# A change to a kernel

A Trainium2 kernel in raw Bass. Each change is traced through the code before it is run; then its result is given, and at the end why.

## The inputs

The reference program's inputs, by name, type and shape:

~~~text
x: float32 [32, 128, 128]
ctx_1024: float32 [32, 77, 128]
L0_attn_Wq: float32 [1024, 128]
L0_attn_Wk: float32 [1024, 128]
L0_attn_Wv: float32 [1024, 128]
L0_attn_Wg: float32 [8, 128]
L0_attn_bg: float32 [8]
L0_attn_Wdl: float32 [96, 128]
L0_attn_Lparam: float32 [8, 12]
L0_attn_Wo: float32 [128, 1024]
L0_attn_ln_g: float32 [128]
L0_attn_ln_b: float32 [128]
L0_xattn_Wq: float32 [128, 128]
L0_xattn_bq: float32 [128]
L0_xattn_Wk: float32 [128, 128]
L0_xattn_bk: float32 [128]
L0_xattn_Wv: float32 [128, 128]
L0_xattn_bv: float32 [128]
L0_xattn_Wo: float32 [128, 128]
L0_xattn_bo: float32 [128]
L0_ffn_norm_weight: float32 [128]
L0_ffn_gate_w: float32 [8, 128]
L0_ffn_w1: float32 [8, 256, 128]
L0_ffn_b1: float32 [8, 256]
L0_ffn_w2: float32 [8, 128, 256]
L0_ffn_b2: float32 [8, 128]
L1_attn_Wqkv: float32 [384, 128]
L1_attn_Wout: float32 [128, 128]
L1_attn_Wpos: float32 [16, 4]
L1_attn_coeffs: float32 [4, 101]
L1_xattn_ln_gamma: float32 [128]
L1_xattn_ln_beta: float32 [128]
L1_xattn_w_q: float32 [128, 1024]
L1_xattn_w_kv: float32 [128, 2048]
L1_xattn_w_out: float32 [1024, 128]
L1_xattn_b_out: float32 [128]
L1_xattn_gate: float32 [1]
L1_ffn_router_w: float32 [16, 128]
L1_ffn_gate_up_proj: float32 [16, 128, 256]
L1_ffn_down_proj: float32 [16, 128, 128]
L1_ffn_shared_gate_w: float32 [512, 128]
L1_ffn_shared_up_w: float32 [512, 128]
L1_ffn_shared_down_w: float32 [128, 512]
~~~

## The kernel

This version passes the check below. Parts that the changes do not touch are left out, as marked.

~~~python
from contextlib import ExitStack
import numpy as np
import concourse.bass as bass
from concourse import mybir
F32 = mybir.dt.float32
BF16 = mybir.dt.bfloat16
U32 = mybir.dt.uint32
ALU = mybir.AluOpType
ACT = mybir.ActivationFunctionType
AX = mybir.AxisListType
P = 128
BATCH = 32
T = 128
D = 128
M = 77
G = 4
GROUPS = BATCH // G
GT = G * T
GM = G * M
# ... lines 20 to 39 left out
class Core:
# ... lines 41 to 45 left out
        self.ident = self.sbuf("ident", [P, P])
# ... lines 47 to 50 left out
        self.bank = ctx.enter_context(nc.psum_tensor("bank", [P, 8, 512], F32))
    def sbuf(self, name, shape, dtype=F32):
        return self.ctx.enter_context(self.nc.sbuf_tensor(name, shape, dtype))
    def semaphore(self, name):
# ... lines 55 to 75 left out
class Moments:
    def __init__(self, core, sbuf, name, eps=LN_EPS):
        self.core, self.nc, self.eps = core, core.nc, eps
        self.stats = sbuf(name + "_stats", [P, G, 6])
        self.moments = sbuf(name + "_moments", [P, G, 2])
        self.variance = sbuf(name + "_variance", [P, G])
        self.rstd = sbuf(name + "_rstd", [P, G])
        self.moments_ready = core.semaphore(name + "_moments_ready")
        self.variance_ready = core.semaphore(name + "_variance_ready")
        self.rstd_ready = core.semaphore(name + "_rstd_ready")
# ... lines 86 to 108 left out
class Norm(Moments):
    def __init__(self, core, sbuf, name):
        super().__init__(core, sbuf, name)
        self.xn = sbuf(name + "_xn", [P, G, D])
        self.xnT = sbuf(name + "_xnT", [P, GT])
        self.xn_ready = core.semaphore(name + "_xn_ready")
        self.flipped = core.semaphore(name + "_flipped")
        self.xnT_ready = core.semaphore(name + "_xnT_ready")
    def source(self, i):
# ... lines 118 to 132 left out
        self.core, self.loads, self.landed, self.count = core, [], {}, {}
    def load(self, stage, name, shape, source, dtype=F32):
        if stage not in self.landed:
            self.landed[stage] = self.core.ctx.enter_context(self.core.nc.semaphore(f"{stage}_weights_landed"))
            self.count[stage] = 0
        tile = self.core.sbuf(name, shape, dtype)
        self.loads.append((stage, tile, source))
        self.count[stage] += 16
        return tile
    def start_loads(self, sp, wanted):
        for stage, tile, source in self.loads:
# ... lines 144 to 147 left out
TB = P // LEVELS
NB = T // TB
# ... lines 150 to 177 left out
def stage1(nc, core, w, scratch):
    with ExitStack() as local:
        core.local = local
        def sbuf(name, shape, dtype=F32):
            return local.enter_context(nc.sbuf_tensor(name, shape, dtype))
# ... lines 183 to 186 left out
        qT = sbuf("s1_qT", [P, G * NB, H1, TB])
# ... lines 188 to 197 left out
        xnT = sbuf("s1_xnT", [P, GT])
# ... lines 199 to 204 left out
        xnT_ready = core.semaphore("s1_xnT_ready")
# ... lines 206 to 210 left out
        exp_ready = core.semaphore("s1_exp_ready")
# ... lines 212 to 227 left out
        x_ready = core.semaphore("s1_x_ready")
# ... lines 229 to 231 left out
        bank = core.bank
        LOGDECAY, LEVEL, SCORE, WORK = 0, 2, 4, 6
        PROJ = H1 + 2 * G
# ... lines 235 to 249 left out
        def keep(copy, k):
            source = bank[:, LOGDECAY + k % 2, :]
# ... lines 252 to 255 left out
        with nc.Block() as block:
# ... lines 257 to 343 left out
            def _(dve):
# ... lines 345 to 367 left out
                def turn(i, more):
# ... lines 369 to 372 left out
                    for n in range(G):
# ... lines 374 to 385 left out
                        for j in range(2):
                            dve.wait_ge(weight_ready, at(i, 2 * G, 2 * n + j + 1))
                            dve.wait_ge(score_done, at(i, 2 * G, 2 * n + j + 1))
                            nc.vector.tensor_tensor(
# ... lines 390 to 392 left out
                                ALU.mult).then_inc(aT_ready, 1)
# ... lines 394 to 406 left out
                    dve.wait_ge(x_ready, at(i, 1, 0))
# ... lines 408 to 417 left out
            def _(pe):
                def small_projections(i):
                    pe.wait_ge(ln.xnT_ready, at(i, 1, 1))
# ... lines 421 to 424 left out
                def project(i, banks):
                    for k in banks:
                        if k < 2:
                            pe.wait_ge(decay_ready, at(i, 2 * G, k - 1))
                        else:
                            pe.wait_ge(kept_by_vector if k % 2 else kept_by_scalar, at(i, PROJ // 2, k // 2))
# ... lines 431 to 457 left out
                def scores_of(i, n):
                    pe.wait_ge(xnT_ready, at(i, 1, 1))
# ... lines 460 to 472 left out
                def turn(i, more):
                    level_of(i, 0)
                    pe.wait_ge(kept_by_scalar, at(i, PROJ // 2, PROJ // 2))
                    pe.wait_ge(kept_by_vector, at(i, PROJ // 2, PROJ // 2))
# ... lines 477 to 499 left out
H = 16
HU = 8
U = G * H // HU
QUADS = 2 * U
SCORE, FLIP, WORK = 0, 4, 6
NORM_FLIP = U - 2
class Softmax:
    def __init__(self, core, sbuf, name, keys, bias=None, shares=False):
        self.core, self.nc, self.keys, self.bias, self.shares = core, core.nc, keys, bias, shares
        self.p = sbuf(name + "_p", [P, 2, HU, keys])
# ... lines 510 to 515 left out
        self.exp_ready = core.semaphore(name + "_exp_ready")
        self.p_flipped = core.semaphore(name + "_p_flipped")
        self.pT_ready = core.semaphore(name + "_pT_ready")
        self.weighed = core.semaphore(name + "_weighed")
# ... lines 520 to 525 left out
    def lower_by_vector(self, dve, i, u):
# ... lines 527 to 531 left out
        scores = self.core.bank[:, first:first + 2, 0:4 * self.keys].rearrange("p g (j m) -> p g j m", m=self.keys)
        dve.wait_ge(self.scored, at(i, U, u + 1))
        dve.wait_ge(self.p_flipped, at(i, QUADS, max(2 * u - 2, 0)))
        if self.bias is None:
# ... lines 536 to 538 left out
            nc.vector.tensor_tensor(p4, scores, peak.rearrange("p (g j) -> p g j", j=4).unsqueeze(3).to_broadcast(
                [P, 2, 4, self.keys]), ALU.subtract).then_inc(self.lowered, 1)
        else:
            h = HU * (u % 2)
            nc.vector.tensor_tensor(p.rearrange("p h m -> p (h m)"), scores.rearrange("p g j m -> p (g j m)"),
                                    self.bias[:, h:h + HU, :].rearrange("p h m -> p (h m)"),
                                    ALU.add).then_inc(self.biased, 1)
# ... lines 546 to 548 left out
            nc.vector.tensor_tensor(p, p, peak.unsqueeze(2).to_broadcast([P, HU, self.keys]),
                                    ALU.subtract).then_inc(self.lowered, 1)
    def banks_read(self):
        return self.lowered if self.bias is None else self.biased
    def exp_by_scalar(self, act, i, u):
        p = self.p[:, u % 2, :, :]
        act.wait_ge(self.lowered, at(i, U, u + 1))
        self.nc.scalar.activation(p, p, ACT.Exp).then_inc(self.exp_ready, 1)
    def share_by_vector(self, dve, i, u):
        nc = self.nc
        p = self.p[:, u % 2, :, :]
        dve.wait_ge(self.exp_ready, at(i, U, u + 1))
        nc.vector.tensor_reduce(self.total[:, u % 2, :], p, AX.X, ALU.add).then_inc(self.total_ready, 1)
# ... lines 562 to 564 left out
        nc.vector.tensor_tensor(p, p, self.inverse[:, u % 2, :].unsqueeze(2).to_broadcast([P, HU, self.keys]),
                                ALU.mult).then_inc(self.share_ready, 1)
    def flip_by_tensor(self, pe, i, u, norm=None):
        nc = self.nc
        pe.wait_ge(self.share_ready if self.shares else self.exp_ready, at(i, U, u + 1))
        for q in (2 * u, 2 * u + 1):
            pe.wait_ge(self.pT_ready, at(i, QUADS, max(q - 1, 0)))
            if norm is not None and q == 2 * NORM_FLIP:
                pe.wait_ge(norm.xnT_ready, at(i + 1, 1, 1))
            for j in range(4):
                last = nc.tensor.transpose(self.core.bank[0:self.keys, FLIP + q % 2, j * T:(j + 1) * T],
                                           self.p[:, u % 2, 4 * (q % 2) + j, :], self.core.ident[:, :])
            last.then_inc(self.p_flipped, 1)
    def pT_by_scalar(self, act, i, u):
        act.wait_ge(self.weighed, at(i, U, max(u - 1, 0)))
        for q in (2 * u, 2 * u + 1):
            h = 4 * (q % 2)
            act.wait_ge(self.p_flipped, at(i, QUADS, q + 1))
            self.nc.scalar.copy(self.pT[0:self.keys, u % 2, h:h + 4, :].rearrange("m h t -> m (h t)"),
                                self.core.bank[0:self.keys, FLIP + q % 2, :]).then_inc(self.pT_ready, 1)
DH = D // H
LANES = 4
LANE = P // LANES
STEP = LANE + DH
def narrow_constants():
    row = np.arange(P)[:, None] % LANE // DH
    return (row == np.arange(LANES)[None, :]).astype(np.float32)
def narrow_weights(w, a, s):
    t = {}
    for name in ("q", "k", "v", "o"):
        t[name] = w.load(s, f"w_{s}_{name}", [P, D], a[f"{s}_w{name}T"])
# ... lines 596 to 602 stand in the diff
def narrow_attention(nc, core, w, s, t, ctxT_dram=None, bias=None):
    cross = ctxT_dram is not None
    keys = M if cross else T
    scale = float(DH) ** -0.5
    with ExitStack() as local:
        core.local = local
        def sbuf(name, shape, dtype=F32):
            return local.enter_context(nc.sbuf_tensor(name, shape, dtype))
        stats = sbuf(s + "_stats", [P, G, 6])
# ... lines 612 to 617 stand in the diff
        qT = sbuf(s + "_qT", [P, GT])
        kT = sbuf(s + "_kT", [P, G, keys])
        own = sbuf(s + "_own", [P, 2, LANES, keys])
        p = sbuf(s + "_p", [P, 2, H, keys])
        peak = sbuf(s + "_peak", [P, 2, H])
        pT = sbuf(s + "_pT", [P, 2, H, T])
        v = sbuf(s + "_v", [P, G, LANES, LANES * STEP])
        ones = sbuf(s + "_ones", [P, LANES * STEP])
# ... lines 626 to 631 stand in the diff
        bq_ready = sem(s + "_bq_ready")
        stats_ready = sem(s + "_stats_ready")
# ... lines 634 to 657 stand in the diff
        out_done = sem(s + "_out_done")
        x_biased = sem(s + "_x_biased")
# ... lines 660 to 687 stand in the diff
                                            kT[:, b % G, :].unsqueeze(1).to_broadcast([P, LANES, keys]),
                                            t["lane_of"][:, :].unsqueeze(2).to_broadcast([P, LANES, keys]),
                                            ALU.mult).then_inc(own_ready, 1)
                def lower(b):
                    for u in range(2):
                        pool.wait_ge(peak_ready, 2 * b + u + 1)
                        part = p[:, b % 2, HU * u:HU * (u + 1), :]
                        nc.gpsimd.tensor_tensor(
                            part, part, peak[:, b % 2, HU * u:HU * (u + 1)].unsqueeze(2).to_broadcast([P, HU, keys]),
                            ALU.subtract).then_inc(lowered, 1)
# ... lines 698 to 704 stand in the diff
                nc.gpsimd.memset(v[:, :, :, :], 0.0).then_inc(cleared, 1)
                pool.wait_ge(cleared, 2)
                nc.gpsimd.memset(ones[:, :].rearrange("p (j c) -> p j c", c=STEP)[:, :, 0:DH],
# ... lines 708 to 713 stand in the diff
                        own_of(b + 1)
                    if not cross:
                        lower(b)
# ... lines 717 to 769 stand in the diff
                    b, g = step - 1, step // G + 1
                    if b >= 0:
                        exp_of(b, 0)
# ... lines 773 to 788 stand in the diff
                    for n in range(G):
                        last = nc.vector.bn_stats(stats[:, n, :], core.x[:, g * G + n, :])
                    last.then_inc(stats_ready, 1)
                    dve.wait_ge(stats_ready, g + 1)
                    core.hold_vector()
# ... lines 794 to 822 stand in the diff
                        bias[:, HU * u:HU * (u + 1), :].rearrange("p h m -> p (h m)"), ALU.add).then_inc(biased, 1)
                def peak_of(b, u):
                    if cross:
                        part = scores_at(u).rearrange("p g (j m) -> p g j m", m=keys)
                        out = peak[:, b % 2, HU * u:HU * (u + 1)].rearrange("p (g j) -> p g j", j=LANES)
                    else:
                        dve.wait_ge(biased, 2 * b + u + 1)
                        part, out = p[:, b % 2, HU * u:HU * (u + 1), :], peak[:, b % 2, HU * u:HU * (u + 1)]
                        if b >= 2:
                            dve.wait_ge(lowered, 2 * (b - 2) + u + 1)
                    nc.vector.tensor_reduce(out, part, AX.X, ALU.max).then_inc(peak_ready, 1)
# ... lines 834 to 840 stand in the diff
                        peak[:, b % 2, HU * u:HU * (u + 1)].rearrange("p (g j) -> p g j", j=LANES).unsqueeze(
                            3).to_broadcast([P, 2, LANES, keys]), ALU.subtract).then_inc(lowered, 1)
                def soften(b):
                    dve.wait_ge(scored, b + 1)
                    if cross:
                        peak_of(b, 0)
# ... lines 847 to 854 left out
                def head_outputs(b):
                    dve.wait_ge(weighed, b + 1)
                    nc.vector.reciprocal(inverse[:, :], bank[:, SUMS, B:B + T]).then_inc(inverse_ready, 1)
                    dve.wait_ge(inverse_ready, b + 1)
                    if b >= 2:
                        dve.wait_ge(out_done, b - 1)
                    nc.vector.tensor_tensor(oT[:, b % 2, :], bank[:, SUMS, A:A + T], inverse[:, :],
                                            ALU.mult).then_inc(o_ready, 1)
                def add_to_x(b):
                    dve.wait_ge(out_done, b + 1)
# ... lines 865 to 916 stand in the diff
                    for r in range(LANES):
                        rows = slice(LANE * r, LANE * (r + 1))
                        last = nc.tensor.matmul(bank[:, SCORE + r, 0:LANES * keys],
                                                qT[rows, b % G * T:(b % G + 1) * T],
# ... lines 921 to 941 stand in the diff
                            for r in range(LANES):
                                last = nc.tensor.matmul(
                                    bank[LANE * r:LANE * (r + 1), SUMS, at_column:at_column + T], of_lane(r, j),
                                    pT[0:keys, b % 2, LANES * r + j, :], start=(j == 0), stop=(j == LANES - 1),
                                    tile_position=(0, LANE * r))
# ... lines 947 to 977 stand in the diff
    w.s3_norm = w.load("s3", "w_s3_norm", [P, 1], a["s3_norm"].unsqueeze(1))
    w.s3_gateT = w.load("s3", "w_s3_gateT", [P, E3], a["s3_gateT"])
    w.s3_w1T = w.load("s3", "w_s3_w1T", [P, E3 * HID], a["s3_w1T"])
    w.s3_b1 = w.load("s3", "w_s3_b1", [P, E3 * CHUNKS], a["s3_b1T"])
    w.s3_w2T = w.load("s3", "w_s3_w2T", [P, E3 * CHUNKS, D], a["s3_w2T"].rearrange("(c p) d -> p c d", p=P))
    w.s3_b2 = w.load("s3", "w_s3_b2", [E3, D], a["s3_b2"])
    w.s3_count = w.load("s3", "w_s3_count", [P, E3], a["count"][0:E3].unsqueeze(0).to_broadcast([P, E3]))
def stage3(nc, core, w):
    with ExitStack() as local:
        core.local = local
        def sbuf(name, shape, dtype=F32):
            return local.enter_context(nc.sbuf_tensor(name, shape, dtype))
# ... lines 990 to 1004 left out
        sem = core.semaphore
# ... lines 1006 to 1021 left out
        x_ready = sem("s3_x_ready")
        core.start_stage(w.landed["s3"], w.count["s3"])
        bank = core.bank
        MISC, LOGITS, HIDDEN, OUT = 0, 1, 2, 6
        with nc.Block() as block:
            @block.gpsimd
            def _(pool):
# ... lines 1029 to 1031 left out
                def turn(i, more):
# ... lines 1033 to 1037 left out
                    nc.gpsimd.tensor_tensor(x, x, total[:, :, :], ALU.add).then_inc(x_ready, 1)
# ... lines 1039 to 1041 left out
            def _(act):
                def xnT_of(i):
                    act.wait_ge(ln.flipped, at(i, 1, 1))
                    nc.scalar.activation(ln.xnT[:, :], bank[:, MISC, :], ACT.Copy,
                                         scale=w.s3_norm[:, 0:1]).then_inc(ln.xnT_ready, 1)
                def turn(i, more):
                    for e in range(E3):
                        if e == 1:
                            act.wait_ge(gap_ready, at(i, 1, 1))
                            nc.scalar.activation(gap[:, :], gap[:, :], ACT.Tanh, scale=0.5).then_inc(tanh_ready, 1)
                        if e == 2:
                            act.wait_ge(combine_flipped, at(i, 1, 1))
                            nc.scalar.copy(combineT[:, :], bank[0:E3, MISC, :]).then_inc(combineT_ready, 1)
                        act.wait_ge(expert_done, at(i, E3, max(e - 1, 0)))
                        for c in range(CHUNKS):
                            k = e * CHUNKS + c
                            act.wait_ge(hidden_done, at(i, E3 * CHUNKS, k + 1))
                            nc.scalar.activation(hT[:, e % 2, c, :], bank[:, HIDDEN + k % 4, :], ACT.Gelu,
                                                 bias=w.s3_b1[:, k:k + 1]).then_inc(hT_ready, 1)
                    if more:
                        xnT_of(i + 1)
                nc.scalar.preload_act_table_set("gelu_and_others")
                xnT_of(0)
                turns(act, turn)
            @block.vector
            def _(dve):
                def norm(i, chain, part):
                    if part == 1:
                        ln.moments_by_vector(chain, ln.source(i))
                    if part == 2:
                        ln.scaled_by_vector(dve, i, ln.xn, ln.source(i), ln.xn_ready)
                    if part == 3:
                        dve.wait_ge(ln.xn_ready, at(i, G, G))
# ... lines 1075 to 1083 left out
                        nc.vector.tensor_tensor(rms.moments[:, :, 1], rms.moments[:, :, 1], square[:, :],
                                                ALU.add).then_inc(rms.moments_ready, 1)
                    if part == 4:
                        dve.wait_ge(rms.rstd_ready, at(i, 1, 1))
                        for n in range(G):
                            nc.vector.tensor_scalar(tokens[:, n, :], ln.xn[:, n, :], rms.rstd[:, n:n + 1], None,
                                                    ALU.mult).then_inc(tokens_ready, 1)
                def route(i, chain):
# ... lines 1092 to 1098 left out
                    nc.vector.tensor_tensor(gap[:, :], best[:, :, 0], best[:, :, 1], ALU.subtract).then_inc(gap_ready, 1)
# ... lines 1100 to 1113 left out
                    nc.vector.tensor_tensor(combine[:, :, :], combine[:, :, :], second[:, :, :],
                                            ALU.add).then_inc(combine_ready, 1)
                def turn(i, more):
# ... lines 1117 to 1121 left out
                    dve.wait_ge(x_ready, at(i, 1, 0))
                    nc.vector.tensor_tensor(total[:, :, :], bank[:, LOGITS, :].rearrange("p (n d) -> p n d", d=D),
                                            ln.xn[:, :, :], ALU.add).then_inc(total_started, 1)
                    dve.wait_ge(total_started, at(i, 1, 1))
                    for e in range(E3):
# ... lines 1127 to 1129 left out
                        for n in range(G):
                            nc.vector.scalar_tensor_tensor(
                                out=total[:, n, :], in0=bank[:, OUT + e % 2, n * D:(n + 1) * D],
                                scalar=combine[:, n, e:e + 1], in1=total[:, n, :], op0=ALU.mult,
                                op1=ALU.add).then_inc(added, 1)
# ... lines 1135 to 1142 left out
            def _(pe):
# ... lines 1144 to 1149 left out
                def logits_of(i):
                    pe.wait_ge(ln.xnT_ready, at(i, 1, 1))
# ... lines 1152 to 1162 left out
                def output_of(i, e):
                    pe.wait_ge(hT_ready, at(i, E3 * CHUNKS, (e + 1) * CHUNKS))
                    pe.wait_ge(added, at(i, E3 * G, max(e - 1, 0) * G))
                    for n in range(G):
                        for c in range(CHUNKS):
                            last = nc.tensor.matmul(bank[:, OUT + e % 2, n * D:(n + 1) * D],
                                                    hT[:, e % 2, c, n * T:(n + 1) * T],
                                                    w.s3_w2T[:, e * CHUNKS + c, :], start=(c == 0),
                                                    stop=(c == CHUNKS - 1))
                    last.then_inc(expert_done, 1)
# ... lines 1173 to 1206 left out
    before = row[None, :] - np.arange(TAPS)[:, None]
# ... lines 1208 to 1213 left out
    w.bias = w.core.sbuf("pos_bias", [P, H, T])
def make_bias(nc, core, w, bias_dram):
    with ExitStack() as local:
        core.local = local
# ... lines 1218 to 1267 left out
def stage5(nc, core, w, ctxT_dram):
    with ExitStack() as local:
        core.local = local
        def sbuf(name, shape, dtype=F32):
            return local.enter_context(nc.sbuf_tensor(name, shape, dtype))
# ... lines 1273 to 1279 left out
        kT = sbuf("s5_kT", [P, H, GM])
        v = sbuf("s5_v", [P, G, H * D])
        sem = core.semaphore
# ... lines 1283 to 1289 left out
        x_ready = sem("s5_x_ready")
# ... lines 1291 to 1297 left out
        bank = core.bank
        VALUES, OUT = WORK, WORK + 1
# ... lines 1300 to 1328 left out
        with nc.Block() as block:
# ... lines 1330 to 1346 left out
            def _(act):
                def xnT_of(i):
                    act.wait_ge(ln.flipped, at(i, 1, 1))
                    nc.scalar.activation(ln.xnT[:, :], bank[:, FLIP, :], ACT.Identity, bias=w.s5_beta[:, 0:1],
                                         scale=w.s5_gamma[:, 0:1]).then_inc(ln.xnT_ready, 1)
# ... lines 1352 to 1376 left out
            def _(dve):
                def norm(i):
                    chain = Chain(dve, chain_v, i, 2)
                    def part(u):
# ... lines 1381 to 1394 left out
                def add_to_x(i, n):
                    dve.wait_ge(sm.weighed, at(i, U, 2 * n + 2))
                    dve.wait_ge(x_biased, at(i, 1, 1))
                    x = core.x[:, bass.ds(i * G + n, 1), :]
                    nc.vector.tensor_tensor(x, bank[:, OUT, 0:D].unsqueeze(1), x,
                                            ALU.add).then_inc(x_ready, 1)
                def turn(i, more):
                    part = norm(i + 1)
# ... lines 1403 to 1420 left out
            def _(pe):
# ... lines 1422 to 1458 left out
                def weigh(i, u):
                    n = u // 2
                    pe.wait_ge(x_ready, at(i, G, n))
                    pe.wait_ge(sm.pT_ready, at(i, QUADS, 2 * u + 2))
                    pe.wait_ge(values_kept, at(i, G * QUARTERS, (n + 1) * QUARTERS))
                    for j in range(HU):
                        h = HU * (u % 2) + j
                        last = nc.tensor.matmul(bank[:, OUT, 0:D], sm.pT[0:M, u % 2, j, :],
                                                v[0:M, n, h * D:(h + 1) * D], start=(h == 0), stop=(h == H - 1))
                    last.then_inc(sm.weighed, 1)
# ... lines 1469 to 1499 left out
def stage6(nc, core, w, out):
    with ExitStack() as local:
        core.local = local
        def sbuf(name, shape, dtype=F32):
            return local.enter_context(nc.sbuf_tensor(name, shape, dtype))
# ... lines 1505 to 1519 left out
        sem = core.semaphore
# ... lines 1521 to 1539 left out
        x_ready = sem("s6_x_ready")
        out_landed = core.plain_semaphore("s6_out_landed")
        core.start_stage(w.landed["s6"], w.count["s6"])
        bank = core.bank
        MISC, LOGITS, MASK, GATE, UP, SUM, OUT = 0, 1, 2, 4, 5, 6, 7
# ... lines 1545 to 1791 left out
        core = Core(nc, ctx)
# ... lines 1793 to 1841 left out
~~~

## The check

Each version is built for the chip and then run in the instruction-level simulator with its race detector on. The run must end, and the outputs must be finite and agree with the reference within bounds. A version can fail by a data race, a semaphore race, a deadlock, NaN or inf, wrong values, a read of memory that it has not written, or a refusal by the build. The simulator fills memory that was never written with NaN and refuses most reads of bytes that still belong to an earlier tile.

## Change 1, to the kernel above

~~~diff
--- before.py
+++ after.py
@@ -596,7 +596,7 @@
     if s == "s2":
         t["bq"] = w.load(s, f"w_{s}_bq", [P, 1], a[f"{s}_bq"].unsqueeze(1))
         t["bk"] = w.load(s, f"w_{s}_bk", [P, 1], a[f"{s}_bk"].unsqueeze(1))
-        t["bv"] = w.load(s, f"w_{s}_bv", [M, D], a[f"{s}_bv"].unsqueeze(0).to_broadcast([M, D]))
+        t["bv"] = w.load(s, f"w_{s}_bv", [P, 1], a[f"{s}_bv"].unsqueeze(1))
         t["bo"] = w.load(s, f"w_{s}_bo", [P, D], a[f"{s}_bo"].unsqueeze(0).to_broadcast([P, D]))
     t["lane_of"] = w.load(s, f"w_{s}_lane_of", [P, LANES], a["lane_of"])
     return t
@@ -612,6 +612,8 @@
         moments = sbuf(s + "_moments", [P, G, 2])
         variance = sbuf(s + "_variance", [P, G])
         rstd = sbuf(s + "_rstd", [P, G])
+        minus_mean = sbuf(s + "_minus_mean", [P, G])
+        shift = sbuf(s + "_shift", [P, G])
         xn = sbuf(s + "_xn", [P, G, D])
         xnT = sbuf(s + "_xnT", [P, GT])
         source = sbuf(s + "_ctxT", [P, GM]) if cross else xnT
@@ -626,6 +628,8 @@
         inverse = sbuf(s + "_inverse", [P, T])
         oT = sbuf(s + "_oT", [P, 2, T])
         bq_scaled = sbuf(s + "_bq_scaled", [P, 1])
+        bv_wide = sbuf(s + "_bv_spread", [P, D])
+        bo = sbuf(s + "_bo_folded", [P, D])
         sem = core.plain_semaphore
         cleared = sem(s + "_cleared")
         ones_ready = sem(s + "_ones_ready")
@@ -634,24 +638,21 @@
         moments_ready = sem(s + "_moments_ready")
         variance_ready = sem(s + "_variance_ready")
         rstd_ready = sem(s + "_rstd_ready")
+        shift_ready = sem(s + "_shift_ready")
+        minus_mean_ready = sem(s + "_minus_mean_ready")
+        bv_ready = sem(s + "_bv_ready")
+        bias_done = sem(s + "_bias_done")
+        bo_ready = sem(s + "_bo_ready")
         xn_ready = sem(s + "_xn_ready")
-        xn_flipped = sem(s + "_xn_flipped")
-        xnT_ready = sem(s + "_xnT_ready")
         ctx_landed = sem(s + "_ctx_landed")
-        k_done = sem(s + "_k_done")
-        k_kept = sem(s + "_k_kept")
-        q_done = sem(s + "_q_done")
-        q_kept = sem(s + "_q_kept")
-        v_done = sem(s + "_v_done")
-        v_kept = sem(s + "_v_kept")
         own_ready = sem(s + "_own_ready")
+        filled = sem(s + "_filled")
+        drained = sem(s + "_drained")
         scored = sem(s + "_scored")
         biased = sem(s + "_biased")
         peak_ready = sem(s + "_peak_ready")
         lowered = sem(s + "_lowered")
         exp_ready = sem(s + "_exp_ready")
-        p_flipped = sem(s + "_p_flipped")
-        pT_ready = sem(s + "_pT_ready")
         weighed = sem(s + "_weighed")
         inverse_ready = sem(s + "_inverse_ready")
         o_ready = sem(s + "_o_ready")
@@ -660,28 +661,54 @@
         x_ready = sem(s + "_x_ready")
         core.start_stage(w.landed[s], w.count[s])
         bank = core.bank
-        SUMS, PROJ = WORK, WORK + 1
-        A, B, OUT = 0, T, 2 * T
+        SUMS, OUT = WORK, WORK + 1
+        A, B = 0, T
         scores_read = lowered if cross else biased
+        place = {}
+        def take(*user):
+            place[user] = len(place)
+        for user in ("xn", "k", "q"):
+            take(user, 0)
+        for step in range(BATCH + 1):
+            g = step // G + 1
+            if step % G == 3 and g < GROUPS:
+                take("k", g)
+            for part in range(2):
+                if step:
+                    take("p", step - 1, 2 * part)
+                    take("p", step - 1, 2 * part + 1)
+                if part == 0 and step % G == 3 and g < GROUPS:
+                    take("q", g)
+                if part == 0 and step % G == 1 and step < BATCH:
+                    take("v", step // G)
+            if step % G == 2 and g < GROUPS:
+                take("xn", g)
+        def flip_bank(*user):
+            return FLIP + place[user] % 2
         with nc.Block() as block:
             if cross:
                 @block.sync
                 def _(sp):
                     for g in range(GROUPS):
                         if g:
-                            sp.wait_ge(v_done, g)
+                            sp.wait_ge(filled, place["v", g - 1] + 1)
                         sp.dma_start(source[:, :], ctxT_dram[:, g * GM:(g + 1) * GM]).then_inc(ctx_landed, 16)
             @block.gpsimd
             def _(pool):
                 def rstd_of(g):
                     pool.wait_ge(moments_ready, g + 1)
+                    nc.gpsimd.tensor_scalar(minus_mean[:, :], moments[:, :, 0], -1.0, 0.0, ALU.mult,
+                                            ALU.add).then_inc(minus_mean_ready, 1)
                     nc.gpsimd.tensor_tensor(variance[:, :], moments[:, :, 1], core.eps[LN_EPS][:, :],
                                             ALU.add).then_inc(variance_ready, 1)
                     pool.wait_ge(variance_ready, g + 1)
                     nc.gpsimd.tensor_tensor(rstd[:, :], variance[:, :], core.minus_half[:, :],
                                             ALU.pow).then_inc(rstd_ready, 1)
+                    pool.wait_ge(minus_mean_ready, g + 1)
+                    pool.wait_ge(rstd_ready, g + 1)
+                    nc.gpsimd.tensor_tensor(shift[:, :], minus_mean[:, :], rstd[:, :], ALU.mult).then_inc(shift_ready, 1)
                 def own_of(b):
-                    pool.wait_ge(k_kept, b // G + 1)
+                    pool.wait_ge(drained, place["k", b // G] + 1)
                     if b >= 2:
                         pool.wait_ge(scored, b - 1)
                     nc.gpsimd.tensor_tensor(own[:, b % 2, :, :],
@@ -698,7 +725,7 @@
                 def bias_x(g):
                     pool.wait_ge(xn_ready, G * (g + 1))
                     x = core.x[:, g * G:(g + 1) * G, :]
-                    nc.gpsimd.tensor_tensor(x, x, t["bo"][:, :].unsqueeze(1).to_broadcast([P, G, D]),
+                    nc.gpsimd.tensor_tensor(x, x, bo[:, :].unsqueeze(1).to_broadcast([P, G, D]),
                                             ALU.add).then_inc(x_biased, 1)
                 rstd_of(0)
                 nc.gpsimd.memset(ones[:, :], 0.0).then_inc(cleared, 1)
@@ -708,6 +735,7 @@
                                  1.0).then_inc(ones_ready, 1)
                 own_of(0)
                 if cross:
+                    pool.wait_ge(bo_ready, 1)
                     bias_x(0)
                 for b in range(BATCH):
                     if b + 1 < BATCH:
@@ -717,53 +745,63 @@
                     g = b // G + 1
                     if g < GROUPS and b % G == 0:
                         rstd_of(g)
-                    if g < GROUPS and b % G == 1 and cross:
+                    if g < GROUPS and b % G == 2 and cross:
                         bias_x(g)
             @block.scalar
             def _(act):
-                def xnT_of(g):
-                    act.wait_ge(xn_flipped, g + 1)
-                    nc.scalar.copy(xnT[:, :], bank[:, PROJ, :]).then_inc(xnT_ready, 1)
+                def xn_of(g):
+                    act.wait_ge(shift_ready, g + 1)
+                    if g:
+                        act.wait_ge(filled, place["xn", g - 1] + 1)
+                    for n in range(G):
+                        nc.scalar.activation(xn[:, n, :], core.x[:, g * G + n, :], ACT.Identity, bias=shift[:, n:n + 1],
+                                             scale=rstd[:, n:n + 1]).then_inc(xn_ready, 1)
+                def keep_xnT(g):
+                    act.wait_ge(filled, place["xn", g] + 1)
+                    nc.scalar.copy(xnT[:, :], bank[:, flip_bank("xn", g), :]).then_inc(drained, 1)
                 def keep_k(g):
-                    act.wait_ge(k_done, g + 1)
+                    act.wait_ge(filled, place["k", g] + 1)
                     if g:
                         act.wait_ge(own_ready, G * g)
-                    out, into = kT[:, :, :].rearrange("p n m -> p (n m)"), bank[:, PROJ, 0:G * keys]
+                    out, into = kT[:, :, :].rearrange("p n m -> p (n m)"), bank[:, flip_bank("k", g), 0:G * keys]
                     if cross:
-                        nc.scalar.activation(out, into, ACT.Identity, bias=t["bk"][:, 0:1]).then_inc(k_kept, 1)
+                        nc.scalar.activation(out, into, ACT.Identity, bias=t["bk"][:, 0:1]).then_inc(drained, 1)
                     else:
-                        nc.scalar.copy(out, into).then_inc(k_kept, 1)
+                        nc.scalar.copy(out, into).then_inc(drained, 1)
                 def keep_q(g):
-                    act.wait_ge(q_done, g + 1)
+                    act.wait_ge(filled, place["q", g] + 1)
                     if g:
                         act.wait_ge(scored, G * g)
+                    q_in = bank[:, flip_bank("q", g), :]
                     if cross:
                         act.wait_ge(bq_ready, 1)
-                        nc.scalar.activation(qT[:, :], bank[:, PROJ, :], ACT.Identity, bias=bq_scaled[:, 0:1],
-                                             scale=scale).then_inc(q_kept, 1)
+                        nc.scalar.activation(qT[:, :], q_in, ACT.Identity, bias=bq_scaled[:, 0:1],
+                                             scale=scale).then_inc(drained, 1)
                     else:
-                        nc.scalar.activation(qT[:, :], bank[:, PROJ, :], ACT.Copy, scale=scale).then_inc(q_kept, 1)
+                        nc.scalar.activation(qT[:, :], q_in, ACT.Copy, scale=scale).then_inc(drained, 1)
                 def keep_v(g):
-                    act.wait_ge(v_done, g + 1)
+                    act.wait_ge(filled, place["v", g] + 1)
                     act.wait_ge(cleared, 2)
                     if g:
                         act.wait_ge(weighed, G * g)
                     nc.scalar.copy(
                         v[0:keys, :, :, :].rearrange("m n g (j c) -> m (n g) j c", c=STEP)[:, :, :, 0:DH],
-                        bank[0:keys, PROJ, :].rearrange("m (x j d) -> m x j d", j=LANES, d=DH)).then_inc(v_kept, 1)
+                        bank[0:keys, flip_bank("v", g), :].rearrange("m (x j d) -> m x j d", j=LANES,
+                                                                     d=DH)).then_inc(drained, 1)
                 def exp_of(b, u):
                     part = p[:, b % 2, HU * u:HU * (u + 1), :]
                     act.wait_ge(lowered, 2 * b + u + 1)
                     nc.scalar.activation(part, part, ACT.Exp).then_inc(exp_ready, 1)
-                def pT_of(b, u):
+                def keep_pT(b, part):
                     if b >= 2:
                         act.wait_ge(weighed, b - 1)
-                    for q in (2 * u, 2 * u + 1):
-                        act.wait_ge(p_flipped, 4 * b + q + 1)
+                    for q in (2 * part, 2 * part + 1):
+                        act.wait_ge(filled, place["p", b, q] + 1)
                         nc.scalar.copy(pT[0:keys, b % 2, 4 * q:4 * q + 4, :].rearrange("m h t -> m (h t)"),
-                                       bank[0:keys, FLIP + q % 2, :]).then_inc(pT_ready, 1)
+                                       bank[0:keys, flip_bank("p", b, q), :]).then_inc(drained, 1)
                 nc.scalar.preload_act_table_set("exp_and_others")
-                xnT_of(0)
+                xn_of(0)
+                keep_xnT(0)
                 keep_k(0)
                 keep_q(0)
                 for step in range(BATCH + 1):
@@ -773,16 +811,19 @@
                     if step % G == 3 and g < GROUPS:
                         keep_k(g)
                     if b >= 0:
-                        exp_of(b, 1)
+                        keep_pT(b, 0)
                     if step % G == 3 and g < GROUPS:
                         keep_q(g)
                     if b >= 0:
-                        pT_of(b, 0)
-                        pT_of(b, 1)
-                    if step % G == 1 and not cross and step < BATCH:
+                        exp_of(b, 1)
+                    if step % G == 1 and step < BATCH:
                         keep_v(step // G)
+                    if b >= 0:
+                        keep_pT(b, 1)
+                    if step % G == 1 and g < GROUPS:
+                        xn_of(g)
                     if step % G == 2 and g < GROUPS:
-                        xnT_of(g)
+                        keep_xnT(g)
             @block.vector
             def _(dve):
                 def moments_of(g):
@@ -794,29 +835,11 @@
                     for n in range(G):
                         last = nc.vector.bn_aggr(moments[:, n, :], stats[:, n, :])
                     last.then_inc(moments_ready, 1)
-                def xn_of(g):
-                    dve.wait_ge(rstd_ready, g + 1)
-                    if g:
-                        dve.wait_ge(xn_flipped, g)
-                    for n in range(G):
-                        nc.vector.tensor_scalar(xn[:, n, :], core.x[:, g * G + n, :], moments[:, n, 0:1],
-                                                rstd[:, n:n + 1], ALU.subtract, ALU.mult).then_inc(xn_ready, 1)
-                def keep_v(g):
-                    dve.wait_ge(v_done, g + 1)
-                    dve.wait_ge(cleared, 2)
-                    if g:
-                        dve.wait_ge(weighed, G * g)
-                    for n in range(G):
-                        last = nc.vector.tensor_tensor(
-                            v[0:keys, n, :, :].rearrange("m g (j c) -> m g j c", c=STEP)[:, :, :, 0:DH],
-                            bank[0:keys, PROJ, n * D:(n + 1) * D].rearrange("m (g j d) -> m g j d", j=LANES, d=DH),
-                            t["bv"][:, :].rearrange("m (g j d) -> m g j d", j=LANES, d=DH), ALU.add)
-                    last.then_inc(v_kept, 1)
                 def scores_at(u):
                     return bank[:, SCORE + 2 * u:SCORE + 2 * u + 2, 0:LANES * keys]
                 def add_bias(b, u):
                     if b >= 2:
-                        dve.wait_ge(p_flipped, 4 * (b - 1))
+                        dve.wait_ge(filled, place["p", b - 2, 3] + 1)
                     nc.vector.tensor_tensor(
                         p[:, b % 2, HU * u:HU * (u + 1), :].rearrange("p h m -> p (h m)"),
                         scores_at(u).rearrange("p g c -> p (g c)"),
@@ -834,7 +857,7 @@
                 def lower(b, u):
                     dve.wait_ge(peak_ready, 2 * b + u + 1)
                     if b >= 2:
-                        dve.wait_ge(p_flipped, 4 * (b - 1))
+                        dve.wait_ge(filled, place["p", b - 2, 3] + 1)
                     nc.vector.tensor_tensor(
                         p[:, b % 2, HU * u:HU * (u + 1), :].rearrange("p (g j) m -> p g j m", j=LANES),
                         scores_at(u).rearrange("p g (j m) -> p g j m", m=keys),
@@ -865,52 +888,59 @@
                     if cross:
                         dve.wait_ge(x_biased, b // G + 1)
                     x = core.x[:, b, :]
-                    nc.vector.tensor_tensor(x, bank[:, SUMS, OUT:OUT + D], x, ALU.add).then_inc(x_ready, 1)
+                    nc.vector.tensor_tensor(x, bank[:, OUT, 0:D], x, ALU.add).then_inc(x_ready, 1)
                 moments_of(0)
-                xn_of(0)
                 if cross:
+                    nc.vector.tensor_copy(bv_wide[:, :], t["bv"][:, 0:1].to_broadcast([P, D])).then_inc(bv_ready, 1)
+                    dve.wait_ge(bias_done, 1)
+                    nc.vector.tensor_tensor(bo[:, :], bank[:, OUT, 0:D], t["bo"][:, :], ALU.add).then_inc(bo_ready, 1)
                     nc.vector.tensor_scalar(bq_scaled[:, :], t["bq"][:, :], scale, None, ALU.mult).then_inc(bq_ready, 1)
-                for step in range(BATCH + 3):
+                for step in range(BATCH + 4):
                     g = step // G + 1
-                    if step >= 3:
-                        add_to_x(step - 3)
                     if step < BATCH:
                         soften(step)
+                    if step >= 4:
+                        add_to_x(step - 4)
                     if 2 <= step < BATCH + 2:
                         head_outputs(step - 2)
-                    if cross and step % G == 1 and step < BATCH:
-                        keep_v(step // G)
                     if step % G == 0 and g < GROUPS:
                         moments_of(g)
-                    if step % G == 1 and g < GROUPS:
-                        xn_of(g)
             @block.tensor
             def _(pe):
+                def fill(*user):
+                    if place[user] >= 2:
+                        pe.wait_ge(drained, place[user] - 1)
+                    return flip_bank(*user)
+                def fold_bias():
+                    pe.wait_ge(bv_ready, 1)
+                    nc.tensor.matmul(bank[:, OUT, 0:D], bv_wide[:, :], t["o"][:, :], start=True,
+                                     stop=True).then_inc(bias_done, 1)
                 def flip_xn(g):
-                    if g:
-                        pe.wait_ge(v_kept, g)
+                    into = fill("xn", g)
                     for n in range(G):
                         pe.wait_ge(xn_ready, G * g + n + 1)
-                        last = nc.tensor.transpose(bank[:, PROJ, n * T:(n + 1) * T], xn[:, n, :], core.ident[:, :])
-                    last.then_inc(xn_flipped, 1)
+                        last = nc.tensor.transpose(bank[:, into, n * T:(n + 1) * T], xn[:, n, :], core.ident[:, :])
+                    last.then_inc(filled, 1)
                 def project_k(g):
-                    pe.wait_ge(xnT_ready, g + 1)
+                    into = fill("k", g)
+                    pe.wait_ge(drained, place["xn", g] + 1)
                     if cross:
                         pe.wait_ge(ctx_landed, (g + 1) * 16)
-                    nc.tensor.matmul(bank[:, PROJ, 0:G * keys], t["k"][:, :], source[:, :], start=True,
-                                     stop=True).then_inc(k_done, 1)
+                    nc.tensor.matmul(bank[:, into, 0:G * keys], t["k"][:, :], source[:, :], start=True,
+                                     stop=True).then_inc(filled, 1)
                 def project_q(g):
-                    pe.wait_ge(k_kept, g + 1)
-                    nc.tensor.matmul(bank[:, PROJ, :], t["q"][:, :], xnT[:, :], start=True,
-                                     stop=True).then_inc(q_done, 1)
+                    into = fill("q", g)
+                    pe.wait_ge(drained, place["xn", g] + 1)
+                    nc.tensor.matmul(bank[:, into, :], t["q"][:, :], xnT[:, :], start=True,
+                                     stop=True).then_inc(filled, 1)
                 def project_v(g):
-                    pe.wait_ge(q_kept, g + 1)
-                    for n in range(G):
-                        last = nc.tensor.matmul(bank[0:keys, PROJ, n * D:(n + 1) * D],
+                    into = fill("v", g)
+                    for n in range(G):
+                        last = nc.tensor.matmul(bank[0:keys, into, n * D:(n + 1) * D],
                                                 source[:, n * keys:(n + 1) * keys], t["v"][:, :], start=True, stop=True)
-                    last.then_inc(v_done, 1)
+                    last.then_inc(filled, 1)
                 def scores_of(b):
-                    pe.wait_ge(q_kept, b // G + 1)
+                    pe.wait_ge(drained, place["q", b // G] + 1)
                     pe.wait_ge(own_ready, b + 1)
                     if b:
                         pe.wait_ge(scores_read, 2 * b)
@@ -921,21 +951,19 @@
                                                 own[rows, b % 2, :, :].rearrange("p j m -> p (j m)"), start=True,
                                                 stop=True, tile_position=(LANE * r, 0))
                     last.then_inc(scored, 1)
-                def flip_p(b, u):
-                    pe.wait_ge(exp_ready, 2 * b + u + 1)
-                    for q in (2 * u, 2 * u + 1):
-                        if 4 * b + q >= 2:
-                            pe.wait_ge(pT_ready, 4 * b + q - 1)
+                def flip_p(b, part):
+                    pe.wait_ge(exp_ready, 2 * b + part + 1)
+                    for q in (2 * part, 2 * part + 1):
+                        into = fill("p", b, q)
                         for j in range(4):
-                            last = nc.tensor.transpose(bank[0:keys, FLIP + q % 2, j * T:(j + 1) * T],
+                            last = nc.tensor.transpose(bank[0:keys, into, j * T:(j + 1) * T],
                                                        p[:, b % 2, 4 * q + j, :], core.ident[:, :])
-                        last.then_inc(p_flipped, 1)
+                        last.then_inc(filled, 1)
                 def weigh(b):
-                    pe.wait_ge(pT_ready, 4 * b + 4)
-                    pe.wait_ge(v_kept, b // G + 1)
+                    pe.wait_ge(drained, max(place["p", b, 3], place["v", b // G]) + 1)
                     pe.wait_ge(ones_ready, 1)
                     if b:
-                        pe.wait_ge(x_ready, b)
+                        pe.wait_ge(o_ready, b)
                     for at_column, of_lane in ((A, lambda r, j: v[0:keys, b % G, r, LANE * j:LANE * (j + 1)]),
                                                (B, lambda r, j: ones[0:keys, LANE * j:LANE * (j + 1)])):
                         for j in range(LANES):
@@ -947,31 +975,37 @@
                     last.then_inc(weighed, 1)
                 def output_of(b):
                     pe.wait_ge(o_ready, b + 1)
-                    nc.tensor.matmul(bank[:, SUMS, OUT:OUT + D], oT[:, b % 2, :], t["o"][:, :], start=True,
+                    if b:
+                        pe.wait_ge(x_ready, b)
+                    elif cross:
+                        pe.wait_ge(bo_ready, 1)
+                    nc.tensor.matmul(bank[:, OUT, 0:D], oT[:, b % 2, :], t["o"][:, :], start=True,
                                      stop=True).then_inc(out_done, 1)
+                if cross:
+                    fold_bias()
                 flip_xn(0)
                 project_k(0)
                 project_q(0)
-                for step in range(BATCH + 2):
+                for step in range(BATCH + 3):
                     g = step // G + 1
                     if step < BATCH:
                         scores_of(step)
                     if step % G == 3 and g < GROUPS:
                         project_k(g)
-                    if step >= 2:
-                        weigh(step - 2)
+                    if 1 <= step <= BATCH:
+                        flip_p(step - 1, 0)
+                    if step >= 3:
+                        output_of(step - 3)
                     if step % G == 3 and g < GROUPS:
                         project_q(g)
+                    if 2 <= step < BATCH + 2:
+                        weigh(step - 2)
                     if step % G == 1 and step < BATCH:
                         project_v(step // G)
                     if 1 <= step <= BATCH:
-                        flip_p(step - 1, 0)
-                    if step >= 2:
-                        output_of(step - 2)
+                        flip_p(step - 1, 1)
                     if step % G == 2 and g < GROUPS:
                         flip_xn(g)
-                    if 1 <= step <= BATCH:
-                        flip_p(step - 1, 1)
 E3, HID = 8, 256
 CHUNKS = HID // P
 def stage3_weights(w, a):
~~~

### Trace

1. Hunks in order.
 - Weights: `bv` becomes `[P, 1]`.
 - New SBUF tiles: `minus_mean`, `shift`, `bv_wide`, `bo`.
 - Semaphores: ten handshakes are removed; `filled`, `drained`, `shift_ready`, `minus_mean_ready`, `bv_ready`, `bias_done` and `bo_ready` are added.
 - Banks: SUMS=6, OUT=7. xn, k, q, v and p share banks 4 and 5 through `place`.
 - Pool: `rstd_of` also makes `shift`; `bias_x` uses `bo` and moves to b%4==2.
 - ACT: takes `xn_of` and every `keep_v`; reordered.
 - DVE: loses `xn_of` and `keep_v`, folds the bias, and `add_to_x` lags 4.
 - PE: `fill`, `fold_bias`, `weigh` on `o_ready`, `output_of` lags 3.

2. Does PE fill in the order of `place`? The start gives xn0=0, k0=1, q0=2. Step 1 gives p(0,0)=3, p(0,1)=4, v0=5, p(0,2)=6, p(0,3)=7. Step 2 gives p(1,0..3)=8..11, xn1=12. Step 3 gives k1=13, p(2,0)=14, p(2,1)=15, q1=16, then 17 and 18. PE at step 3 runs `project_k`, `flip_p(2,0)`, `project_q`, `flip_p(2,1)`, which matches. At step 1 it runs `flip_p(0,0)`, `project_v(0)`, `flip_p(0,1)`, also matching. Step 31 has g=8, so no k or q; step 32 has p(31) only. PE trips 33 and 34 fill nothing. The last place is 159.

3. Does ACT drain in that order? Step 3 has `keep_k`, `keep_pT(2,0)`, `keep_q`, `exp_of`, `keep_pT(2,1)`; step 1 has `keep_pT(0,0)`, `keep_v`, `keep_pT(0,1)`; step 2 ends with `keep_xnT`. All match. Only PE raises `filled` and only ACT raises `drained`, so no count can be met by another engine. The Trainium skill states that matmuls complete in program order and that ACT is strict FIFO, so a count names one event.

4. Can PE overwrite a bank being drained? `fill` waits `drained >= place - 1`, meaning place-2, the previous user of that bank, is drained. For q1=16 the wait is 15, and p(2,0)=14 is done. Closed.

5. xn on ACT. `xn_of(g)` waits `shift_ready >= g+1`, which follows `rstd_ready`, so both operands exist. Its overwrite waits for `filled` of xn(g-1). Identity with scale rstd and bias -mean*rstd gives (x-mean)*rstd. Can Pool overwrite `rstd` or `shift` early? `rstd_of(2)` runs at b=4; at b=3 `own_of(4)` waited for drained k1, which follows drained xn1 and hence all eight `xn_ready`. `rstd_of(1)` follows `own_of(0)`, which waited for k0 in the same way.

6. `moments` overwrite: `moments_of(1)` at DVE step 0 follows `soften(0)`, which waits for scored 1, which waits for drained q0, xnT0, xn0 and shift0. The Pool reads are behind it; the same chain serves later groups.

7. `xnT` overwrite by `keep_xnT(1)` waits `filled >= 13`; v0=5 and q0=2 were filled earlier, so the readers are done. In cross, sp waits `filled` for v(g-1) before reloading `source`, and `project_k` waits `ctx_landed`. `project_v` follows that wait on PE. `kT` waits `own_ready` 4g and `qT` waits `scored` 4g, both reached before their fill at step 4g-1.

8. `v` and `pT`. `keep_v(g)` waits `weighed >= 4g`; `weigh(4g-1)` is issued in PE step 4g+1 before `project_v(g)`, so this is no cycle. Zero columns are guarded by `cleared` 2. Its shape is keys x 16 x 4 x 8 on both sides. `weigh(b)` waits for the later of p(b,3) and v; for b=0 this is 8, covering v0=5. `keep_pT(b)` waits `weighed` b-1, released at PE step b. `p` reuse waits for `filled` of p(b-2,3).

9. Bank 6: `weigh(b)` waits `o_ready >= b`, raised by the second reader in `head_outputs(b-1)`; the reciprocal precedes it through `inverse_ready`. Bank 7: `output_of(b)` waits `x_ready >= b`, after `add_to_x(b-1)` read it. For b=0 in cross `bo_ready` guards the fold's read. `oT` reuse waits `out_done >= b-1`.

10. Could DVE and PE block each other? At PE step 10, `output_of(7)` needs `x_ready` 7, from `add_to_x(6)` at DVE step 10, behind `soften(10)`. That needs scored 11, issued at the start of PE step 10, and p(8,3) filled at step 9. `add_to_x(6)` needs out_done 7, from PE step 9. `weigh(8)` needs `o_ready` 8, from DVE step 9 (`head_outputs(7)`). `head_outputs(8)` at DVE step 10 then needs `weigh(8)`. No cycle. At the tail, PE step 34 does output 31 and DVE step 35 adds it.

11. Could Pool block? `bias_x(1)` at b=2 waits `xn_ready` 8 from ACT step 1, which needs `rstd_of(1)` at Pool b=0, which needs `moments_of(1)` at DVE step 0. Each lies earlier. At startup Pool runs `rstd_of(0)`, then `own_of(0)`, then waits `bo_ready`; DVE and PE reach it through `bv_ready` and `bias_done` independently of Pool. `keep_q(0)` waits `bq_ready`, placed after `bias_done`; PE has already issued the fold first. Closed.

12. x writes: in cross, `bias_x` waits all xn reads; `add_to_x` waits `x_biased`. Without cross, `out_done` follows scores, which follow the xn reads.

13. Is the fold right? The matmul gives sum over k of bv[k]*o[k,n] in every row. `oT` is divided by its sum, so weights total 1. Row 32r+8j+d of `oT` is v column (4r+j)*8+d: slice 32j of a 40-step layout puts j's values at 8j. The natural order of bv matches. `bo` is written by DVE before Pool reads it.

14. Operands: Pool's additions touch only SBUF; DVE's fold has one PSUM input; ACT's new reads use per-partition `[P, 1]` scalars. Identity is already used in this stage. Net space growth is about half a KiB and semaphores fall by three. The body of `soften` is partly left out (lines 847 to 854); nothing printed suggests it names a removed semaphore.

15. No fault follows. The riskiest new access is PE's refill of the shared banks 4 and 5, closed by `pe.wait_ge(drained, place[user] - 1)` with all three orders equal. The forecast is a pass.

Verdict before the run: it passes the check (chance of passing: 89 in 100).

### Result

The version passed the check.

## Why change 1 passed

A near version deadlocked:

~~~text
DeadlockException: Deadlock detected!
simulate(): machine quiescent with 13 timeline(s) still parked — deadlock:
  The program has branches, so an instruction said to be still to come may never run.
  Core 0: SP is stuck at I-1406 (DMACopy, kernel.py:696): s2_v_done (Sem161) is 0 and must be >= 1. Nothing found on this core adds to it.
  Core 0: DVE is stuck at I-2258 (Reciprocal, kernel.py:881): s2_weighed (Sem170) is 1 and must be >= 2. PE I-3011 (Matmult, kernel.py:972) would add 1, but comes 46 instructions after I-2959, where PE is stuck; 30 more instructions would add to it.
[cut]
~~~

From that version to this one:

~~~diff
--- before.py
+++ after.py
@@ -646,5 +646,4 @@
         xn_ready = sem(s + "_xn_ready")
         ctx_landed = sem(s + "_ctx_landed")
-        v_done = sem(s + "_v_done")
         own_ready = sem(s + "_own_ready")
         filled = sem(s + "_filled")
@@ -693,5 +692,5 @@
                     for g in range(GROUPS):
                         if g:
-                            sp.wait_ge(v_done, g)
+                            sp.wait_ge(filled, place["v", g - 1] + 1)
                         sp.dma_start(source[:, :], ctxT_dram[:, g * GM:(g + 1) * GM]).then_inc(ctx_landed, 16)
             @block.gpsimd
~~~

The place most easily broken is SP's reload of `source` with the next group's context. The old gate, `v_done`, lost its only increment when `project_v` began to end in `last.then_inc(filled, 1)`. This version waits `sp.wait_ge(filled, place["v", g - 1] + 1)`.

For g=1 that is 6, since v0 has place 5. k0 has place 1 and v0 place 5, and PE alone raises `filled`, in `place` order. So 6 means both readers of the old `source` are done. PE reaches `project_v(0)` at step 1 and needs the new context only in `project_k(1)` at step 3, so no cycle forms.

The near version kept `v_done` in SP's wait. Its message says `s2_v_done` is 0, must be >= 1, and "Nothing found on this core adds to it". The second load is then never issued. PE likely stops at `pe.wait_ge(ctx_landed, (g + 1) * 16)`, needing 32. `weigh(1)` comes after that call in step 3, which fits DVE seeing `s2_weighed` at 1 where `head_outputs(1)` needs 2.

The deciding rule, that a wait needs a reachable increment, comes from the message and the code. The Trainium skill's in-order completion of matmuls supports reading `filled` as a place.

On a chip. No chip run of this version is shown, and a pass in the simulator leaves that open.

The trace in hindsight. The forecast was right. Steps 2 and 3 decide it by matching the three orders and naming PE as the only raiser of `filled`; step 7 applies that to SP's wait, though without its count of 6 for g=1.

Step 14 is false for one of the two kinds of call: "Identity is already used in this stage". Before the change only the `cross` branches used `ACT.Identity`; without `cross` the scalar engine used `copy`, `ACT.Copy` and `ACT.Exp`. The use is new there and harmless: the Trainium skill lists identity among the functions present in every table set.

Step 14 also leans on unprinted lines of `soften`. The pass settles that doubt for the simulator, along with the value of the bias fold in step 13.

To carry over. When several handshakes are merged into one counted semaphore, look for every wait on each old name, those on a DMA-issuing queue included, and check that an increment still feeds it. Then check that the new count covers every reader of the buffer and is reached before the refill is needed.
